# A change to a kernel

A Trainium2 kernel in raw Bass. Each change is traced through the code before it is run; then its result is given, and at the end why.

## The inputs

From the reference program:

~~~python
kernel_name = 'mk_vit_tower_cls_d1_tok_img1024_r4_1208ae'
~~~

The reference program's inputs, by name, type and shape:

~~~text
x: float32 [8, 64, 256, 4]
cls_tok: float32 [1, 1, 256]
L0_tok_Wq_w: float32 [64, 64]
L0_tok_Wq_b: float32 [64]
L0_tok_Wk_w: float32 [64, 64]
L0_tok_Wk_b: float32 [64]
L0_tok_Wv_w: float32 [64, 64]
L0_tok_Wv_b: float32 [64]
L0_tok_w_bias: float32 [256, 256]
L0_tok_out_w: float32 [256, 256]
L0_tok_out_b: float32 [256]
L0_tok_ln_g: float32 [256]
L0_tok_ln_b: float32 [256]
L0_tok_local_mask: bool [256, 256]
L0_attn_w_qkv: float32 [256, 3072]
L0_attn_reattn_w: float32 [16, 16]
L0_attn_ln_gamma: float32 [16]
L0_attn_ln_beta: float32 [16]
L0_attn_w_out: float32 [1024, 256]
L0_attn_b_out: float32 [256]
L0_ffn_w_gate: float32 [1024, 256]
L0_ffn_w_up: float32 [1024, 256]
L0_ffn_w_down: float32 [256, 1024]
~~~

## The kernel

This version passes the check below. Parts that the changes do not touch are left out, as marked.

~~~python
from contextlib import ExitStack
import concourse.bass as bass
from concourse import mybir
F32 = mybir.dt.float32
BF16 = mybir.dt.bfloat16
U8 = mybir.dt.uint8
U32 = mybir.dt.uint32
ALU = mybir.AluOpType
ACT = mybir.ActivationFunctionType
AX = mybir.AxisListType.X
P = 128
B = 8
T = 256
TT = T // P
# ... lines 15 to 17 left out
H = 16
DH = 64
HP = H // 2
INNER = H * DH
QG = 8
IB = P // QG
GH = 4
NGRP = H // GH
AW = T + 2
CQ, ONE = P, P + 1
NMIX = TT * 2 * 2
NO = HP // 2
# ... lines 30 to 46 left out
        self.sem, self.n = sem, len(steps)
        self.order = {s: i + 1 for i, s in enumerate(steps)}
        assert len(self.order) == self.n
    def at(self, b, step):
        return b * self.n + self.order[step]
    def before(self, b, step):
        return b * self.n + self.order[step] - 1
def is_(b, n):
    return isinstance(b, int) and b == n
def build(nc, t):
    with ExitStack() as ctx:
        def sb(name, shape, dt=F32):
            return ctx.enter_context(nc.sbuf_tensor(name, shape, dt))
        def sem(name):
            return ctx.enter_context(nc.semaphore(name))
        def stage(name, steps):
            return Stage(sem(name), steps)
        ident = sb("ident", [P, P])
        ident_bf = sb("ident_bf", [P, P], BF16)
        ones = sb("ones", [P, P])
# ... lines 67 to 72 stand in the diff
        b_kv = sb("b_kv", [P, 2 * P])
        ew_t = sb("ew_t", [P, TT, T])
# ... lines 75 to 106 left out
        qz = sb("qz", [P, 2, 2, T])
        kt = sb("kt", [P, 2, T])
        nsck = sb("nsck", [P, H, TT])
        mx = sb("mx", [P, H, TT])
        nb = sb("nb", [P, H, TT])
        sums = sb("sums", [P, H, TT])
        dck = sb("dck", [P, H, TT])
        eck = sb("eck", [P, H, TT])
        tot = sb("tot", [P, H, TT])
        rr = sb("rr", [P, H, TT])
        pck = sb("pck", [P, TT, H])
        pst = sb("pst", [P, 2, GH, TT, T])
        sqc = sb("sqc", [H, T + 1])
        mq = sb("mq", [H, 1])
        nq = sb("nq", [H, 1])
# ... lines 122 to 124 left out
        pckt = sb("pckt", [H, T + 1])
        pg = sb("pg", [P, TT * IB, T])
# ... lines 127 to 135 stand in the diff
        qln = sb("qln", [P, TT])
        qy0 = sb("qy0", [P, TT])
# ... lines 138 to 142 left out
        cvar = s257
        ack = sb("ack", [H + 1, T + 1])
# ... lines 145 to 150 left out
        st_f = sb("st_f", [P, TT, 6])
# ... lines 152 to 171 left out
        bank = [big[2][:, 0:512], big[2][:, 512:1024]]\
# ... lines 173 to 183 left out
        s_sh = [sem("s_sh0"), sem("s_sh1")]
        s_out = sem("s_out")
        def ffn_stages(tag, tiles):
# ... lines 187 to 201 stand in the diff
        setup_act = stage("setup_act", ["ew"])
        setup_pe = stage("setup_pe", ["ct", "q", "k", "tot", "v", "z"])
        setup_pool = stage("setup_pool", ["crs"] + [(x, i) for i in range(3) for x in ("r", "w", "c")])
        pairs, grps, mixes = range(HP), range(NGRP), range(NMIX)
        pe_a = stage("pe_a", [("kv", 0), ("kv", 1), "q", "den", "num", "h", "xt"])
        act_a = stage("act_a", [("ek", 0), ("ek", 1), "tanh", "xt"])
        dve_a = stage("dve_a", [("kv", 0), ("kv", 1), "rd", "t", "y", "h1", ("st", 0), ("st", 1), ("ag", 0),
                                ("ag", 1), "ve", ("n", 0), ("n", 1), ("st2", 0), ("st2", 1), ("ag2", 0),
                                ("ag2", 1), "ve2", ("n2", 0), ("n2", 1)])
# ... lines 211 to 225 stand in the diff
        pool_s = stage("pool_s", ["pcc"])
        r_order, sq_order, a_order = [], [("sq", 0)], [("v", 0)]
        for n in mixes:
            r_order += [("r", n)] + {2: ["ca"], 3: ["cv"]}.get(n, [])
# ... lines 230 to 237 stand in the diff
        act_o = stage("act_o", o_steps)
        dve_o = stage("dve_o", [("ob", g) for g in range(NO)] + [("h3", 0), ("h3", 1)])
        pool_o = stage("pool_o", ["oc", "ac"])
        pe_v = stage("pe_v", [(tt, hf) for tt in range(TT) for hf in range(2)])
        act_v = stage("act_v", [(tt, hf) for tt in range(TT) for hf in range(2)])
        ff = ffn_stages("f", TT)
# ... lines 244 to 248 left out
        mix_rep, mix16, kd = y0[:, 0, 0:H], y0[0:H, 0, 16:16 + H], y0[:, 0, 32:32 + QG]
# ... lines 250 to 276 left out
        def _(sp):
# ... lines 278 to 284 left out
            def regroup(b):
                for g in grps:
                    if g == 0:
                        if is_(b, 0):
                            sp.wait_ge(setup_pe.sem, setup_pe.at(0, "z"))
# ... lines 290 to 296 stand in the diff
                                         pst[:, g % 2, j, it, :]).then_inc(s_sh[g % 2], 16)
            def store(b):
                for tt in range(TT):
                    sp.wait_ge(ff["dve"].sem, ff["dve"].at(b, ("o", tt)))
                    sp.dma_start(out_d[b, 1 + tt * P:1 + (tt + 1) * P, :], h3[:, tt, :]).then_inc(s_out, 16)
            def iteration(b, do_scores, do_mixer):
                if do_scores:
# ... lines 304 to 328 left out
        def _(pe):
            mm = nc.tensor.matmul
            def mixer_qkv(b):
# ... lines 332 to 337 left out
                if not is_(b, 0):
                    pe.wait_ge(dve_s.sem, dve_s.at(b - 1, "pckt"))
                for c in range(MC):
                    last = mm(bank[2][:, c * T:(c + 1) * T], w_q_tok[:], xt[:, c, :], start=True, stop=True)
                last.then_inc(pe_a.sem, 1)
# ... lines 343 to 348 stand in the diff
                    for c in range(MC):
# ... lines 350 to 353 left out
            def mixer_out(b):
                pe.wait_ge(dve_a.sem, dve_a.at(b, "y"))
                pe.wait_ge(act_a.sem, act_a.at(b, "tanh"))
                if not is_(b, 0) and not is_(b, 1):
                    pe.wait_ge(dve_o.sem, dve_o.at(b - 2, ("h3", 1)))
                for tt in range(TT):
                    for c in range(MC):
                        last = mm(bank[2][:, tt * M:(tt + 1) * M], yt[:, c, tt * P:(tt + 1) * P],
                                  tok_out_w[:, c, :], start=(c == 0), stop=(c == MC - 1))
                last.then_inc(pe_a.sem, 1)
            def mixer_turn(b):
                for tt in range(TT):
                    pe.wait_ge(dve_a.sem, dve_a.at(b, ("n2", tt)))
                    if tt == 0 and not is_(b, 0):
                        pe.wait_ge(dve_r.sem, dve_r.at(b - 1, "ca"))
# ... lines 369 to 372 left out
            def scores(b):
# ... lines 374 to 384 left out
                last.then_inc(pe_s.sem, 1)
# ... lines 386 to 392 stand in the diff
                            pe.wait_ge(setup_dve.sem, setup_dve.at(0, "z"))
# ... lines 394 to 397 left out
                                      xnt[:, c, :], start=(c == 0), stop=(c == MC - 1))
# ... lines 399 to 405 stand in the diff
                        pe.wait_ge(dve_r.sem, dve_r.at(b - 1, ("a", NMIX - 2 + p)))
                    for j in range(2):
                        for it in range(TT):
                            last = mm(big[p % 2][:, (j * TT + it) * T:(j * TT + it + 1) * T],
                                      qz[:, p % 2, j, it * P:(it + 1) * P], kt[:, p % 2, :],
                                      start=True, stop=True)
                    last.then_inc(pe_s.sem, 1)
# ... lines 413 to 417 left out
            def turn_class(b):
                pe.wait_ge(dve_s.sem, dve_s.at(b, ("pck", NGRP - 1)))
                pe.wait_ge(dve_s.sem, dve_s.at(b, "sq"))
                for it in range(TT):
                    last = nc.tensor.transpose(bank[2][0:H, it * P:(it + 1) * P], pck[:, it, :], ident[:])
                last.then_inc(pe_s.sem, 1)
            def mix_class(b):
                pe.wait_ge(dve_s.sem, dve_s.at(b, "pckt"))
# ... lines 426 to 461 left out
                        pe.wait_ge(dve_r.sem, dve_r.at(b, "cvc"))
# ... lines 463 to 471 left out
            def attend(b, it, g):
                cols = slice(0, P + 2) if it == 0 else mixed(it)
                n = cols.stop - cols.start
                if g == 0:
                    pe.wait_ge(dve_r.sem, dve_r.at(b, ("a", NMIX // 2 * (it + 1) - 1)))
                    if it == 0:
                        if is_(b, 0):
                            pe.wait_ge(setup_dve.sem, setup_dve.at(0, "one_col"))
                        pe.wait_ge(act_v.sem, act_v.at(b, (1, 1)))
                    elif not is_(b, B - 1) and not is_(b, B - 2):
                        pe.wait_ge(dve_a.sem, dve_a.at(b + 2, ("kv", 1)))
                if g >= 2:
                    pe.wait_ge(act_o.sem, act_o.at(b, ("o", it, g - 2)))
                elif (it, g) == (0, 1) and not is_(b, B - 1):
                    pe.wait_ge(act_a.sem, act_a.at(b + 1, "xt"))
                for q in range(2):
                    for j in range(2):
                        h = 4 * g + 2 * q + j
                        for jt in range(TT):
                            last = mm(o_bank(it, g)[j * DH:(j + 1) * DH, q * T:q * T + n],
                                      v[:, jt, h * DH:(h + 1) * DH], an[:, jt, h, cols],
                                      start=(jt == 0), stop=(jt == TT - 1))
                last.then_inc(pe_o.sem, 1)
            def project(b, it):
                pe.wait_ge(act_o.sem, act_o.at(b, ("o", it, NO - 1)))
                if it == 1 and not is_(b, B - 1):
                    pe.wait_ge(dve_s.sem, dve_s.at(b + 1, "pckt"))
                    if not is_(b, B - 2):
                        pe.wait_ge(act_a.sem, act_a.at(b + 2, "tanh"))
                dst = bank[2][:, it * M:(it + 1) * M]
                for p in range(HP):
                    mm(dst, ot[:, p, in_ot(it)], w_out[:, p, :], start=(p == 0), stop=False)
                mm(dst, ack[:, it * P:(it + 1) * P], z_cls[:], start=False, stop=True).then_inc(pe_o.sem, 1)
            def ffn(b, st, rows, tiles):
                def turn_x(tt):
                    if tt:
                        pe.wait_ge(st["dve"].sem, st["dve"].at(b, ("hh", tt - 1)))
# ... lines 509 to 515 stand in the diff
                                                   xq[0:rows, tt, c * P:(c + 1) * P], ident_bf[0:rows, 0:rows])
                    last.then_inc(st["pe"].sem, 1)
                def gate_up(tt):
                    pe.wait_ge(st["act"].sem, st["act"].at(b, ("xt", tt)))
# ... lines 520 to 525 stand in the diff
                                          w[:, c, hf * 512:(hf + 1) * 512], start=(c == 0), stop=(c == MC - 1))
                    last.then_inc(st["pe"].sem, 1)
                def turn_h(tt):
# ... lines 529 to 531 left out
                    elif st is fc:
                        pe.wait_ge(ff["dve"].sem, ff["dve"].at(B - 1, ("o", 1)))
# ... lines 534 to 537 left out
                def down(tt):
                    pe.wait_ge(st["act"].sem, st["act"].at(b, ("ht", tt)))
                    for k in range(FK):
                        last = mm(bank[3][0:rows, 0:M], hqt[:, k, 0:rows], w_down[:, k, :],
                                  start=(k == 0), stop=(k == FK - 1))
                    last.then_inc(st["pe"].sem, 1)
                return turn_x, gate_up, turn_h, down
            def setup_turn_class():
                pe.wait_ge(setup_dve.sem, setup_dve.at(0, "cn"))
                for c in range(MC):
                    last = nc.tensor.transpose(bank[3][:, c * P:(c + 1) * P], cls_norm[:, c * P:(c + 1) * P], ident[:])
                last.then_inc(setup_pe.sem, 1)
            def setup_class_qk():
                pe.wait_ge(s_w, 16 * len(SETUP_SP))
                pe.wait_ge(setup_dve.sem, setup_dve.at(0, "ct"))
# ... lines 553 to 573 left out
            def iteration(b, do_scores, do_mixer):
# ... lines 575 to 592 left out
                project(b, 0)
                if do_scores:
                    scores(b + 1)
                turn_x, gate_up, turn_h, down = ffn(b, ff, P, TT)
                turn_x(0)
                gate_up(0)
                if do_scores:
# ... lines 600 to 618 stand in the diff
                turn_h(1)
                down(1)
# ... lines 621 to 624 left out
            mixer_out(0)
# ... lines 626 to 645 left out
            turn_x, gate_up, turn_h, down = ffn(0, fc, B, 1)
# ... lines 647 to 651 left out
        def _(act):
            A = nc.scalar.activation
            def mixer_tanh(b):
                act.wait_ge(pe_a.sem, pe_a.at(b, "q"))
                if is_(b, 0):
                    act.wait_ge(setup_dve.sem, setup_dve.at(0, "hbq"))
                else:
                    act.wait_ge(dve_a.sem, dve_a.at(b - 1, "y"))
                A(th[:], bank[2][:, :].rearrange("p (c l) -> p c l", c=MC), ACT.Tanh, bias=half_bq[:, 0:1],
                  scale=0.5).then_inc(act_a.sem, 1)
            def mixer_exp(b):
                for st in range(TT):
                    act.wait_ge(dve_a.sem, dve_a.at(b, ("kv", st)))
                    A(kv[:, st, :, 0, :], kv[:, st, :, 0, :], ACT.Exp).then_inc(act_a.sem, 1)
            def mixer_turned(b):
                act.wait_ge(pe_a.sem, pe_a.at(b, "xt"))
                if not is_(b, 0):
                    act.wait_ge(pe_s.sem, pe_s.at(b - 1, ("s", HP - 1)))
                    act.wait_ge(pool_x.sem, pool_x.at(b - 1, "xnv"))
                A(xnt[:], bank[2][:, :].rearrange("p (c l) -> p c l", c=MC), ACT.Copy).then_inc(act_a.sem, 1)
            def scores(b):
# ... lines 673 to 679 stand in the diff
                    if p < HP - 1:
                        q(p + 1)
                    act.wait_ge(dve_s.sem, dve_s.at(b, ("nb", p)))
                    if p % 2 == 0 and not (is_(b, 0) and g < 2):
                        act.wait_ge(s_sh[g % 2], 16 * GH * TT * (b * 2 + g // 2))
                    for j in range(2):
                        for it in range(TT):
                            h = 2 * p + j
                            last = A(pst[:, g % 2, h % GH, it, :],
                                     big[p % 2][:, (j * TT + it) * T:(j * TT + it + 1) * T], ACT.Exp,
                                     bias=nb[:, h, it:it + 1], scale=SCALE, accum_out=sums[:, h, it:it + 1])
                    last.then_inc(act_s.sem, 1)
                    if p % 2:
# ... lines 693 to 702 stand in the diff
                    act.wait_ge(pe_r.sem, pe_r.at(b, ("r", n)))
                    if n < 2 and not is_(b, 0):
                        act.wait_ge(ff["dve"].sem, ff["dve"].at(b - 1, ("r2", 1)))
                    A(sqb[:, n % 2, :], big[n % 3][:, :], ACT.Square, scale=0.25).then_inc(act_r.sem, 1)
                square(0)
                for n in mixes:
                    if n < NMIX - 1:
                        square(n + 1)
                    act.wait_ge(dve_r.sem, dve_r.at(b, ("v", n)))
                    if n == 0 and is_(b, 0):
                        act.wait_ge(setup_pool.sem, setup_pool.at(0, ("r", 2)))
                    A(y0[:, n % 2, :], var[:, n % 2, :], ACT.Ln, bias=eps_re[:, 0:1]).then_inc(act_r.sem, 1)
                    act.wait_ge(act_r.sem, act_r.at(b, ("ln", n)))
                    A(y0[:, n % 2, :], y0[:, n % 2, :], ACT.Exp, scale=-0.5).then_inc(act_r.sem, 1)
                    if n == 0:
                        act.wait_ge(pe_r.sem, pe_r.at(b, "ca"))
                        A(s32[:], bank[2][:, 0:TT * H].rearrange("p (t g) -> p t g", t=TT), ACT.Square, scale=0.25)\
                            .then_inc(act_r.sem, 1)
                        A(s257, bank[2][0:H, 64:64 + T + 1], ACT.Square, scale=0.25).then_inc(act_r.sem, 1)
                        values(b, 0, 0)
                    elif n == 2:
                        act.wait_ge(dve_r.sem, dve_r.at(b, "qv"))
                        A(qln[:], qvar[:], ACT.Ln, bias=eps_re[:, 0:1]).then_inc(act_r.sem, 1)
                        act.wait_ge(act_r.sem, act_r.at(b, "qln"))
                        A(qy0[:], qln[:], ACT.Exp, scale=-0.5).then_inc(act_r.sem, 1)
                        act.wait_ge(dve_r.sem, dve_r.at(b, "cvc"))
# ... lines 729 to 744 left out
            def attend(b, it, g):
                act.wait_ge(pe_o.sem, pe_o.at(b, ("o", it, g)))
                if it == 0:
                    act.wait_ge(dve_o.sem, dve_o.at(b, ("ob", g)))
                if g == 0 and not is_(b, 0):
                    act.wait_ge(pool_o.sem, pool_o.at(b - 1, "oc"))
                    act.wait_ge(pe_o.sem, pe_o.at(b - 1, ("out", it)))
                dst = slice(0, P + 1) if it == 0 else in_ot(it)
                n = dst.stop - dst.start
                for q in range(2):
                    p = 2 * g + q
                    last = A(ot[:, p, dst], o_bank(it, g)[:, q * T:q * T + n], ACT.Identity, bias=obias[:, p:p + 1],
                             scale=gamma[:, p:p + 1])
                last.then_inc(act_o.sem, 1)
            def values(b, tt, hf):
                if (tt, hf) == (0, 0) and not is_(b, 0):
                    act.wait_ge(pe_o.sem, pe_o.at(b - 1, ("o", 1, NO - 1)))
                act.wait_ge(pe_v.sem, pe_v.at(b, (tt, hf)))
                A(v[:, tt, hf * 512:(hf + 1) * 512], bank[3][:, :], ACT.Copy).then_inc(act_v.sem, 1)
            def ffn_x(b, st, rows, tt):
                act.wait_ge(st["pe"].sem, st["pe"].at(b, ("xt", tt)))
                A(xqt[:, :, tt * P:tt * P + rows],
                  big0_bf[:, 0:MC * P].rearrange("p (c l) -> p c l", c=MC)[:, :, 0:rows],
                  ACT.Copy).then_inc(st["act"].sem, 1)
# ... lines 769 to 772 left out
            def ffn_h(b, st, rows, tt):
                act.wait_ge(st["pe"].sem, st["pe"].at(b, ("ht", tt)))
                if tt:
                    act.wait_ge(st["pe"].sem, st["pe"].at(b, ("dn", tt - 1)))
                A(hqt[:, :, 0:rows], bank3_bf[:, 0:FK * P].rearrange("p (k l) -> p k l", k=FK)[:, :, 0:rows],
                  ACT.Copy).then_inc(st["act"].sem, 1)
            def iteration(b, do_scores, do_mixer):
                mix(b, do_scores)
                if do_scores:
                    scores(b + 1)
                ffn_x(b, ff, P, 0)
                ffn_tanh(b, ff, P, 0)
# ... lines 785 to 795 stand in the diff
            for dst, src in SETUP_ACT:
# ... lines 797 to 799 left out
            act.wait_ge(setup_dve.sem, setup_dve.at(0, "wb"))
            A(ew_t[:], ew_t[:], ACT.Exp).then_inc(setup_act.sem, 1)
# ... lines 802 to 816 left out
        def _(dve):
            V = nc.vector
            def rsqrt_step(b, st, waits, names, var_ap, y_ap, w_ap, out_ap):
                dve.wait_ge(*waits)
                V.scalar_tensor_tensor(out=w_ap, in0=y_ap, scalar=-0.5, in1=y_ap, op0=ALU.mult, op1=ALU.mult)\
                    .then_inc(st.sem, 1)
                dve.wait_ge(st.sem, st.at(b, names[0]))
                V.scalar_tensor_tensor(out=w_ap, in0=var_ap, scalar=EPS_RE, in1=w_ap, op0=ALU.add, op1=ALU.mult)\
                    .then_inc(st.sem, 1)
                dve.wait_ge(st.sem, st.at(b, names[1]))
                V.scalar_tensor_tensor(out=out_ap, in0=w_ap, scalar=1.5, in1=y_ap, op0=ALU.add, op1=ALU.mult)\
                    .then_inc(st.sem, 1)
# ... lines 829 to 854 left out
            def mixer_y(b):
                th_f, yt_f = th[:].rearrange("p c l -> p (c l)"), yt[:].rearrange("p c l -> p (c l)")
                dve.wait_ge(pe_a.sem, pe_a.at(b, "den"))
                if not is_(b, 0):
                    dve.wait_ge(pe_a.sem, pe_a.at(b - 1, "h"))
                V.reciprocal(yt_f, bank[0][:, :]).then_inc(dve_a.sem, 1)
                dve.wait_ge(dve_a.sem, dve_a.at(b, "rd"))
                dve.wait_ge(act_a.sem, act_a.at(b, "tanh"))
                V.scalar_tensor_tensor(out=th_f, in0=th_f, scalar=1.0, in1=yt_f, op0=ALU.add, op1=ALU.mult)\
                    .then_inc(dve_a.sem, 1)
                dve.wait_ge(dve_a.sem, dve_a.at(b, "t"))
                dve.wait_ge(pe_a.sem, pe_a.at(b, "num"))
                V.scalar_tensor_tensor(out=yt_f, in0=th_f, scalar=0.5, in1=bank[1][:, :], op0=ALU.mult,
                                       op1=ALU.mult).then_inc(dve_a.sem, 1)
            def mixer_out(b):
                dve.wait_ge(pe_a.sem, pe_a.at(b, "h"))
                dve.wait_ge(pool_a.sem, pool_a.at(b, "res"))
                if not is_(b, 0):
                    dve.wait_ge(pool_h.sem, pool_h.at(b - 1, "hold"))
                V.tensor_tensor(h2[:].rearrange("p t m -> p (t m)"), bank[2][:, :],
                                xr[:].rearrange("p t m -> p (t m)"), ALU.add).then_inc(dve_a.sem, 1)
                dve.wait_ge(dve_a.sem, dve_a.at(b, "h1"))
                norm_stats(b, dve_a, h2, P, range(TT), st_a, mv_a, ve_a, ("st", "ag", "ve"))
                norm_apply(b, dve_a, h2, h2, P, range(TT), mv_a, rs_a, pool_a, "rs")
# ... lines 879 to 881 left out
            def mixer_norm(b):
                norm_apply(b, dve_a, h2, xn, P, range(TT), mv_a, rs_a, pool_a, "rs2")
            def scores(b, between={}):
                dve.wait_ge(pe_s.sem, pe_s.at(b, "class"))
                V.tensor_scalar(nsck[:].rearrange("p h t -> p t h"),
                                bank[2][:, 0:TT * H].rearrange("p (t h) -> p t h", t=TT), -SCALE, None, ALU.mult)\
                    .then_inc(dve_s.sem, 1)
                V.tensor_copy(sqc[:, 0:T], bank[2][0:H, 64:64 + T]).then_inc(dve_s.sem, 1)
                dve.wait_ge(dve_s.sem, dve_s.at(b, "sq"))
# ... lines 891 to 899 stand in the diff
                    V.tensor_tensor(tot[:, hs, :], sums[:, hs, :], eck[:, hs, :], ALU.add).then_inc(dve_s.sem, 1)
                    dve.wait_ge(dve_s.sem, dve_s.at(b, ("tot", g)))
                    V.reciprocal(rr[:, hs, :], tot[:, hs, :]).then_inc(dve_s.sem, 1)
                    dve.wait_ge(dve_s.sem, dve_s.at(b, ("r", g)))
                    if g == 0 and not is_(b, 0):
# ... lines 905 to 920 stand in the diff
                        .then_inc(dve_s.sem, 1)
                    dve.wait_ge(dve_s.sem, dve_s.at(b, ("mx", p)))
                    V.scalar_tensor_tensor(out=nb[:, hs, :], in0=mx[:, hs, :], scalar=-SCALE, in1=nsck[:, hs, :],
                                           op0=ALU.mult, op1=ALU.min).then_inc(dve_s.sem, 1)
                    if p % 2:
                        g = slice(p // 2 * GH, (p // 2 + 1) * GH)
                        dve.wait_ge(dve_s.sem, dve_s.at(b, ("nb", p)))
                        V.tensor_tensor(dck[:, g, :], nb[:, g, :], nsck[:, g, :], ALU.subtract)\
                            .then_inc(dve_s.sem, 1)
# ... lines 930 to 934 left out
                dve.wait_ge(act_s.sem, act_s.at(b, "eq"))
                V.reciprocal(rq[:, 0:1], sumq[:, 0:1]).then_inc(dve_s.sem, 1)
                dve.wait_ge(dve_s.sem, dve_s.at(b, "rq"))
                V.tensor_scalar(pq[:], pq[:], rq[:, 0:1], None, ALU.mult).then_inc(dve_s.sem, 1)
                dve.wait_ge(pe_s.sem, pe_s.at(b, "pt"))
                V.tensor_copy(pckt[:, 0:T], bank[2][0:H, 0:T]).then_inc(dve_s.sem, 1)
            def mix(b, do_scores):
                def variance(n):
                    dve.wait_ge(act_r.sem, act_r.at(b, ("sq", n)))
                    V.reduce_sum(var[:, n % 2, :].rearrange("p (i k) -> p i k", k=QG),
                                 sqb[:, n % 2, :].rearrange("p (i g k) -> p i k g", g=H, k=QG), AX)\
                        .then_inc(dve_r.sem, 1)
                def class_parts():
                    rsqrt_step(b, dve_r, (act_r.sem, act_r.at(b, "qex")), ("qn1", "qn2"), qvar[:], qy0[:], qw[:], qrs[:])
                    rsqrt_step(b, dve_r, (act_r.sem, act_r.at(b, "cex")), ("cn1", "cn2"), cvar, cln, cw, cw)
                    dve.wait_ge(dve_r.sem, dve_r.at(b, "cn3"))
                    if not is_(b, 0):
                        dve.wait_ge(pool_o.sem, pool_o.at(b - 1, "ac"))
                    V.tensor_tensor(an[:, :, :, CQ], bank[2][:, 0:TT * H].rearrange("p (t g) -> p t g", t=TT),
                                    qrs[:].unsqueeze(2).to_broadcast([P, TT, H]), ALU.mult).then_inc(dve_r.sem, 1)
                    V.tensor_tensor(ack[0:H, :], bank[2][0:H, 64:64 + T + 1], cw, ALU.mult).then_inc(dve_r.sem, 1)
                variance(0)
                for n in mixes:
# ... lines 958 to 967 stand in the diff
                            dve.wait_ge(pe_o.sem, pe_o.at(b - 1, ("out", 1)))
                        else:
                            dve.wait_ge(setup_pool.sem, setup_pool.at(0, ("c", 2)))
                            V.memset(an[:, :, :, ONE], 1.0).then_inc(setup_dve.sem, 1)
# ... lines 972 to 992 stand in the diff
                if g == 0 and not is_(b, 0):
                    dve.wait_ge(act_o.sem, act_o.at(b - 1, ("o", 1, NO - 1)))
                V.tensor_tensor(obias[:, 2 * g:2 * g + 2],
                                o_bank(0, g)[:, :].rearrange("p (q l) -> p q l", q=2)[:, :, ONE],
                                beta[:, 2 * g:2 * g + 2], ALU.mult).then_inc(dve_o.sem, 1)
            def project(b, it):
                dve.wait_ge(pe_o.sem, pe_o.at(b, ("out", it)))
                if it == 0:
                    dve.wait_ge(pool_h.sem, pool_h.at(b, "hold"))
                    if not is_(b, 0):
                        dve.wait_ge(s_out, 16 * TT * b)
                V.tensor_tensor(h3[:, it, :], bank[2][:, it * M:(it + 1) * M], hold[:, it, :], ALU.add)\
                    .then_inc(dve_o.sem, 1)
# ... lines 1006 to 1042 left out
            def ffn_h(b, st, rows, tt, between=None):
                s, r, c = st["dve"], slice(0, rows), slice(tt, tt + 1)
                w = sqb[r, tt, :]
                dve.wait_ge(st["act"].sem, st["act"].at(b, ("tanh", tt)))
# ... lines 1047 to 1056 stand in the diff
                dve.wait_ge(s.sem, s.at(b, ("th", tt)))
                V.reciprocal(s2[r, c], hm[r, c]).then_inc(s.sem, 1)
# ... lines 1059 to 1063 left out
                V.tensor_scalar(w, w, s2u[r, c], ROUND, ALU.mult, ALU.add).then_inc(s.sem, 1)
# ... lines 1065 to 1068 left out
            def ffn_out(b, st, rows, tt):
                s, r = st["dve"], slice(0, rows)
                dve.wait_ge(st["pe"].sem, st["pe"].at(b, ("dn", tt)))
                V.scalar_tensor_tensor(out=h3[r, tt, :], in0=bank[3][r, 0:M], scalar=cd[r, tt:tt + 1],
                                       in1=h3[r, tt, :], op0=ALU.mult, op1=ALU.add).then_inc(s.sem, 1)
            def iteration(b, do_scores, do_mixer):
                mix(b, do_scores)
                h3_0 = dve_o.sem, dve_o.at(b, ("h3", 0))
                if do_scores:
                    scores(b + 1, {0: lambda: ffn_stats(b, ff, P, 0, h3_0), 1: lambda: ffn_norm(b, ff, P, 0),
                                   3: lambda: ffn_quant(b, ff, P, 0)})
                else:
                    ffn_x(b, ff, P, 0, h3_0)
                if do_mixer:
# ... lines 1083 to 1096 stand in the diff
                ins.then_inc(s.sem, 1)
            def done(step):
                dve.wait_ge(s.sem, s.at(0, step))
            then(V.memset(qz[:], 0.0))
# ... lines 1101 to 1106 stand in the diff
            then(V.bn_stats(st_f[:, 0, :], cls_row[:]))
            done("cst")
            then(V.bn_aggr(mv_f[:, 0, :], st_f[:, 0, :]))
            done("cag")
            then(V.tensor_scalar(ve_f[:, 0:1], mv_f[:, 0, 1:2], EPS_LN, None, ALU.add))
            dve.wait_ge(s_w2, 16 * len(SETUP_ACT))
            then(V.tensor_tensor(ew_t[:], ew_t[:], mask_raw, ALU.mult))
# ... lines 1114 to 1116 left out
            dve.wait_ge(setup_pe.sem, setup_pe.at(0, "ct"))
# ... lines 1118 to 1194 left out
        def _(pool):
            G = nc.gpsimd
# ... lines 1197 to 1215 left out
            def mixer_out(b):
                power(b, pool_a, dve_a, ve_a, rs_a, P, slice(0, TT), "ve")
                pool.wait_ge(dve_a.sem, dve_a.at(b, ("n", 1)))
                G.tensor_tensor(h2[:], h2[:], tok_g[:].unsqueeze(1).to_broadcast([P, TT, M]), ALU.mult)\
                    .then_inc(pool_a.sem, 1)
                pool.wait_ge(pool_a.sem, pool_a.at(b, "g"))
                G.tensor_tensor(h2[:], h2[:], tok_b[:].unsqueeze(1).to_broadcast([P, TT, M]), ALU.add)\
                    .then_inc(pool_a.sem, 1)
            def mixer_norm(b):
                power(b, pool_a, dve_a, ve_a, rs_a, P, slice(0, TT), "ve2")
            def copy_xn(b):
                pool.wait_ge(act_a.sem, act_a.at(b, "xt"))
                if not is_(b, 0):
                    pool.wait_ge(pe_v.sem, pe_v.at(b - 1, (TT - 1, 1)))
# ... lines 1230 to 1235 stand in the diff
                    pool.wait_ge(dve_o.sem, dve_o.at(b - 1, ("h3", 1)))
                else:
                    pool.wait_ge(setup_pe.sem, setup_pe.at(0, "ct"))
                copy_after_wait(hold[:], h2[:]).then_inc(pool_h.sem, 1)
            def class_probability(b):
                pool.wait_ge(dve_s.sem, dve_s.at(b, "pq"))
                if not is_(b, 0):
                    pool.wait_ge(pe_r.sem, pe_r.at(b - 1, "ca"))
                copy_after_wait(pckt[:, T:T + 1], pq[:, T:T + 1]).then_inc(pool_s.sem, 1)
            def class_columns(b):
                pool.wait_ge(act_o.sem, act_o.at(b, ("o", 0, NO - 1)))
                pool.wait_ge(dve_r.sem, dve_r.at(b, "ca"))
                copy_after_wait(idle[:], neg_half[:])
# ... lines 1249 to 1256 stand in the diff
                if do_scores:
                    class_probability(b + 1)
                if do_mixer:
                    residual(b + 2)
                    mixer_values(b + 2)
                if do_scores:
# ... lines 1263 to 1266 left out
            pool.wait_ge(setup_dve.sem, setup_dve.at(0, "cve"))
            G.tensor_tensor(rs_f[:, 0:1], ve_f[:, 0:1], neg_half[:, 0:1], ALU.pow).then_inc(setup_pool.sem, 1)
# ... lines 1269 to 1274 left out
            for i, w in enumerate((w_gate, w_up, w_down)):
# ... lines 1276 to 1278 left out
                G.tensor_scalar(raw[i], raw[i], -ROUND, 1.0, ALU.add, ALU.mult).then_inc(setup_pool.sem, 1)
# ... lines 1280 to 1293 left out
def kernel(**inputs):
# ... lines 1295 to 1309 left out
    arrays = {
# ... lines 1311 to 1315 left out
        "b_q_tok": np.tile(x["L0_tok_Wq_b"], 2).reshape(P, 1),
        "b_kv_tok": np.concatenate([np.tile(x["L0_tok_Wk_b"], 2), np.tile(x["L0_tok_Wv_b"], 2)]),
# ... lines 1318 to 1322 left out
        "mix_rep": np.repeat(x["L0_attn_reattn_w"], QG, axis=0), "mix16": x["L0_attn_reattn_w"],
        "gamma": np.repeat(x["L0_attn_ln_gamma"], DH).reshape(HP, P).T,
        "beta": np.repeat(x["L0_attn_ln_beta"], DH).reshape(HP, P).T,
        "w_out": chunks(x["L0_attn_w_out"]).reshape(P, HP, M), "b_out": x["L0_attn_b_out"].reshape(1, M),
        "gate_t": chunks(x["L0_ffn_w_gate"].T).reshape(P, 8, T),
# ... lines 1328 to 1334 stand in the diff
    arrays = {k: np.ascontiguousarray(a) for k, a in arrays.items()}
# ... lines 1336 to 1342 left out
~~~

## The check

Each version is built for the chip and then run in the instruction-level simulator with its race detector on. The run must end, and the outputs must be finite and agree with the reference within bounds. A version can fail by a data race, a semaphore race, a deadlock, NaN or inf, wrong values, a read of memory that it has not written, or a refusal by the build. The simulator fills memory that was never written with NaN and refuses most reads of bytes that still belong to an earlier tile.

## Change 1, to the kernel above

~~~diff
--- before.py
+++ after.py
@@ -67,6 +67,7 @@
         neg_half = sb("neg_half", [P, 2])
         idle = sb("idle", [P, 2])
         eps_re = sb("eps_re", [P, 1])
+        half = sb("half", [P, 1])
         w_q_tok = sb("w_q_tok", [P, P])
         w_kv_tok = sb("w_kv_tok", [P, 2 * P])
         half_bq = sb("half_bq", [P, 1])
@@ -127,9 +128,9 @@
         sqb = sb("sqb", [P, 2, 1024])
         var = sb("var", [P, 2, 64])
         y0 = sb("y0", [P, 2, 64])
-        nwt = sb("nwt", [P, 64])
-        nww = sb("nww", [P, 64])
-        rstd = sb("rstd", [P, 64])
+        nwx = sb("nwx", [P, 2, 64])
+        nww = sb("nww", [P, 2, 64])
+        rstd = sb("rstd", [P, 2, 64])
         an = sb("an", [P, TT, H, AW])
         s32 = sb("s32", [P, TT, H])
         qvar = sb("qvar", [P, TT])
@@ -187,15 +188,13 @@
             each = range(tiles)
             x_part = ["st", "ag", "ve", "n", "am", "amc", "sx", "sxs", "cg", "cgh", "cu", "cgu", "q1", "q2"]
             h_part = ["t", "hh", "ah", "th", "s2", "s2u", "cd", "r1", "r2"]
-            order = [(x, 0) for x in x_part + h_part] + [(x, tt) for tt in each[1:] for x in x_part]\
-                + [("o", 0)] + [(x, tt) for tt in each[1:] for x in h_part + ["o"]]
             return dict(
                 pe=stage(f"pe_{tag}", [(x, tt) for tt in each for x in ("xt", "gu", "ht", "dn")]),
                 act=stage(f"act_{tag}", [(x, tt) for tt in each for x in ("xt", "tanh", "ht")]),
-                dve=stage(f"dve_{tag}", order),
+                dve=stage(f"dve_{tag}", [(x, tt) for tt in each for x in x_part + h_part + ["o"]]),
                 pool=stage(f"pool_{tag}", [("rs", tt) for tt in each]))
         setup_dve = stage("setup_dve", [
-            "qz", "ones", "nh", "er", "ack", "hbq", "cst", "cag", "cve", "wb", "cn", "ct",
+            "qz", "ones", "nh", "er", "half", "ack", "hbq", "cst", "cag", "cve", "wb", "cn", "ct",
             "rm", "rms", "ctr", "mix", "rm16", "rms16", "ctr16", ("abs", 0), ("abs", 1), ("abs", 2),
             "mean", "meanc", "wsc", "qc", "kc", ("ukp", 0), ("uk", 0), ("ukp", 1), ("uk", 1), ("uqp", 0),
             ("uq", 0), ("uqp", 1), ("uq", 1), "scp", "scr", "scd", "scc", "vg", "vb", "vbt", "z", "one_col"])
@@ -211,15 +210,17 @@
         pool_a = stage("pool_a", ["res", ("ekv", 0), ("ekv", 1), "rs", "g", "b", "rs2"])
         pool_h = stage("pool_h", ["hold"])
         pool_x = stage("pool_x", ["xnv"])
+        pool_r = stage("pool_r", [(x, n) for n in mixes for x in ("x", "hx", "yy", "w")])
         pe_s = stage("pe_s", ["class", ("qk", 0)]
                      + [x for p in pairs for x in ([("qk", p + 1)] if p < HP - 1 else []) + [("s", p)]] + ["pt"])
         act_s = stage("act_s", [("q", 0)] + [x for p in pairs for x in
-                      ([("q", p + 1)] if p < HP - 1 else []) + [("e", p)] + ([("eck", p // 2)] if p % 2 else [])]
-                      + ["eq"])
+                      ([("q", p + 1)] if p < HP - 1 else []) + [("e", p)] + ([("eck", p // 2)] if p % 2 else [])
+                      + ([("n", p // 2 - 1)] if p and p % 2 == 0 else [])]
+                      + ["eq", ("n", NGRP - 1)])
         finish = ["tot", "r", "pck", "p"]
-        dve_s = stage("dve_s", ["sck", "sq", "mq", "nq", ("k", 0)]
+        dve_s = stage("dve_s", ["sck", "sq", "mq", "nq"]
                       + [x for p in pairs for x in
-                         ([("k", p + 1)] if p < HP - 1 else []) + [("mx", p), ("nb", p)]
+                         [("mx", p), ("nb", p)]
                          + ([("d", p // 2)] if p % 2 else [])
                          + ([(f, p // 2 - 1) for f in finish] if p and p % 2 == 0 else [])]
                       + [(f, NGRP - 1) for f in finish] + ["rq", "pq", "pckt"])
@@ -230,8 +231,8 @@
             sq_order += ([("sq", n + 1)] if n < NMIX - 1 else []) + [("ln", n), ("ex", n)]\
                 + {0: ["qs", "cs"], 2: ["qln", "qex", "cln", "cex"]}.get(n, [])
             a_order += ([("v", n + 1)] if n < NMIX - 1 else [])\
-                + (["qn1", "qn2", "qn3", "cn1", "cn2", "cn3", "qa", "ca"] if n == 3 else [])\
-                + [(x, n) for x in ("n1", "n2", "n3", "a")] + {0: ["qv"], 1: ["cvc"]}.get(n, [])
+                + {1: ["cvc"], 3: ["qn1", "qn2", "qn3", "cn1", "cn2", "cn3", "qa", "ca"]}.get(n, [])\
+                + [("n3", n), ("a", n)] + {0: ["qv"]}.get(n, [])
         pe_r, act_r, dve_r = stage("pe_r", r_order), stage("act_r", sq_order), stage("dve_r", a_order)
         o_steps = [("o", it, g) for it in range(TT) for g in range(NO)]
         pe_o = stage("pe_o", o_steps[:NO] + [("out", 0)] + o_steps[NO:] + [("out", 1)])
@@ -290,7 +291,7 @@
                         else:
                             sp.wait_ge(pe_r.sem, pe_r.at(b - 1, ("r", NMIX - 1)))
                     sp.wait_ge(dve_s.sem, dve_s.at(b, ("p", g)))
-                    for j in range(GH):
+                    for j in range(GH - 1):
                         for it in range(TT):
                             h = g * GH + j
                             sp.dma_start(pg[h * QG:(h + 1) * QG, it * IB:(it + 1) * IB, :],
@@ -343,6 +344,8 @@
             def mixer_sums(b):
                 pe.wait_ge(act_a.sem, act_a.at(b, ("ek", 1)))
                 pe.wait_ge(dve_a.sem, dve_a.at(b, ("kv", 1)))
+                if not is_(b, 0) and not is_(b, 1):
+                    pe.wait_ge(act_o.sem, act_o.at(b - 2, ("o", 1, NO - 1)))
                 for two in range(2):
                     if two:
                         pe.wait_ge(pool_a.sem, pool_a.at(b, ("ekv", 1)))
@@ -386,7 +389,6 @@
                 def qk(p):
                     if p >= 2:
                         pe.wait_ge(act_s.sem, act_s.at(b, ("q", p - 2)))
-                        pe.wait_ge(dve_s.sem, dve_s.at(b, ("k", p - 2)))
                     elif p == 1:
                         pe.wait_ge(dve_s.sem, dve_s.at(b, "sq"))
                         if is_(b, 0):
@@ -399,7 +401,6 @@
                     last.then_inc(pe_s.sem, 1)
                 def dots(p):
                     pe.wait_ge(act_s.sem, act_s.at(b, ("q", p)))
-                    pe.wait_ge(dve_s.sem, dve_s.at(b, ("k", p)))
                     if p >= 2:
                         pe.wait_ge(act_s.sem, act_s.at(b, ("e", p - 2)))
                     elif not is_(b, 0):
@@ -509,7 +510,7 @@
                     elif st is fc:
                         pe.wait_ge(ff["dve"].sem, ff["dve"].at(B - 1, ("hh", 1)))
                     elif not is_(b, B - 1):
-                        pe.wait_ge(act_s.sem, act_s.at(b + 1, ("e", HP - 1)))
+                        pe.wait_ge(act_s.sem, act_s.at(b + 1, ("e", HP - 2)))
                     pe.wait_ge(st["dve"].sem, st["dve"].at(b, ("q2", tt)))
                     for c in range(MC):
                         last = nc.tensor.transpose(big0_bf[:, c * P:c * P + rows],
@@ -520,6 +521,8 @@
                     if st is ff and tt == 0 and is_(b, 0):
                         pe.wait_ge(setup_pool.sem, setup_pool.at(0, ("c", 2)))
                     for k, w in enumerate((w_gate, w_up)):
+                        if k and st is ff and tt == 0 and not is_(b, B - 1):
+                            pe.wait_ge(act_s.sem, act_s.at(b + 1, ("e", HP - 1)))
                         for hf in range(2):
                             for c in range(MC):
                                 last = mm(big[k][0:rows, hf * 512:(hf + 1) * 512], xqt[:, c, tt * P:tt * P + rows],
@@ -600,19 +603,17 @@
                     turn_class(b + 1)
                 if do_mixer:
                     mixer_qkv(b + 2)
-                attend(b, 1, 0)
-                attend(b, 1, 1)
+                for g in range(NO):
+                    attend(b, 1, g)
                 turn_h(0)
-                attend(b, 1, 2)
-                attend(b, 1, 3)
-                project(b, 1)
-                down(0)
                 if do_mixer:
                     mixer_sums(b + 2)
+                down(0)
+                project(b, 1)
+                if do_mixer:
+                    mixer_out(b + 2)
                 turn_x(1)
                 gate_up(1)
-                if do_mixer:
-                    mixer_out(b + 2)
                 if do_scores:
                     mix_heads(b + 1, 0)
                     mix_heads(b + 1, 1)
@@ -673,7 +674,21 @@
                 def q(p):
                     act.wait_ge(pe_s.sem, pe_s.at(b, ("qk", p)))
                     A(qz[0:DH, p % 2, 0, :], bank[2 * (p % 2)][0:DH, 0:T], ACT.Copy)
-                    A(qz[DH:P, p % 2, 1, :], bank[2 * (p % 2)][DH:P, 0:T], ACT.Copy).then_inc(act_s.sem, 1)
+                    A(qz[DH:P, p % 2, 1, :], bank[2 * (p % 2)][DH:P, 0:T], ACT.Copy)
+                    A(kt[:, p % 2, :], bank[2 * (p % 2) + 1][:, 0:T], ACT.Copy).then_inc(act_s.sem, 1)
+                def normalise(g):
+                    act.wait_ge(dve_s.sem, dve_s.at(b, ("r", g)))
+                    h = (g + 1) * GH - 1
+                    for it in range(TT):
+                        last = A(pst[:, g % 2, GH - 1, it, :], pst[:, g % 2, GH - 1, it, :], ACT.Copy,
+                                 scale=rr[:, h, it:it + 1])
+                    last.then_inc(act_s.sem, 1)
+                    act.wait_ge(act_s.sem, act_s.at(b, ("n", g)))
+                    if g == 0 and is_(b, 0):
+                        act.wait_ge(setup_pe.sem, setup_pe.at(0, "z"))
+                    for it in range(TT):
+                        act.dma_start(pg[h * QG:(h + 1) * QG, it * IB:(it + 1) * IB, :],
+                                      pst[:, g % 2, GH - 1, it, :]).then_inc(s_sh[g % 2], 16)
                 q(0)
                 for p in pairs:
                     g = p // 2
@@ -693,10 +708,13 @@
                         act.wait_ge(dve_s.sem, dve_s.at(b, ("d", g)))
                         hs = slice(g * GH, (g + 1) * GH)
                         A(eck[:, hs, :], dck[:, hs, :], ACT.Exp).then_inc(act_s.sem, 1)
+                    elif p:
+                        normalise(g - 1)
                 act.wait_ge(dve_s.sem, dve_s.at(b, "nq"))
                 if not is_(b, 0):
                     act.wait_ge(pe_r.sem, pe_r.at(b - 1, "ca"))
                 A(pq[:], sqc[:], ACT.Exp, bias=nq[:, 0:1], scale=SCALE, accum_out=sumq[:, 0:1]).then_inc(act_s.sem, 1)
+                normalise(NGRP - 1)
             def mix(b, do_scores):
                 nc.scalar.preload_act_table_set("natural_log_exp_and_others")
                 def square(n):
@@ -785,11 +803,9 @@
                 if do_mixer:
                     mixer_exp(b + 2)
                     mixer_tanh(b + 2)
-                attend(b, 1, 0)
-                attend(b, 1, 1)
+                for g in range(NO):
+                    attend(b, 1, g)
                 ffn_h(b, ff, P, 0)
-                attend(b, 1, 2)
-                attend(b, 1, 3)
                 ffn_x(b, ff, P, 1)
                 ffn_tanh(b, ff, P, 1)
                 ffn_h(b, ff, P, 1)
@@ -891,9 +907,6 @@
                 V.reduce_max(mq[:, 0:1], sqc[:], AX).then_inc(dve_s.sem, 1)
                 dve.wait_ge(dve_s.sem, dve_s.at(b, "mq"))
                 V.tensor_scalar(nq[:, 0:1], mq[:, 0:1], -SCALE, None, ALU.mult).then_inc(dve_s.sem, 1)
-                def k(p):
-                    dve.wait_ge(pe_s.sem, pe_s.at(b, ("qk", p)))
-                    V.tensor_copy(kt[:, p % 2, :], bank[2 * (p % 2) + 1][:, 0:T]).then_inc(dve_s.sem, 1)
                 def finish_group(g):
                     hs = slice(g * GH, (g + 1) * GH)
                     dve.wait_ge(act_s.sem, act_s.at(b, ("eck", g)))
@@ -905,16 +918,13 @@
                         dve.wait_ge(pe_s.sem, pe_s.at(b - 1, "pt"))
                     V.tensor_tensor(pck[:, :, hs].rearrange("p t h -> p h t"), eck[:, hs, :], rr[:, hs, :],
                                     ALU.mult).then_inc(dve_s.sem, 1)
-                    for j in range(GH):
+                    for j in range(GH - 1):
                         for it in range(TT):
                             h = g * GH + j
                             last = V.tensor_scalar(pst[:, g % 2, j, it, :], pst[:, g % 2, j, it, :],
                                                    rr[:, h, it:it + 1], None, ALU.mult)
                     last.then_inc(dve_s.sem, 1)
-                k(0)
                 for p in pairs:
-                    if p < HP - 1:
-                        k(p + 1)
                     hs = slice(2 * p, 2 * p + 2)
                     dve.wait_ge(pe_s.sem, pe_s.at(b, ("s", p)))
                     V.reduce_max(mx[:, hs, :], big[p % 2][:, :].rearrange("p (h t l) -> p h t l", h=2, t=TT), AX)\
@@ -958,10 +968,14 @@
                     it, jt, hf = group(n)
                     if n < NMIX - 1:
                         variance(n + 1)
-                    if n == 3:
+                    if n == 1:
+                        dve.wait_ge(pe_r.sem, pe_r.at(b, "cv"))
+                        V.tensor_copy(cvar, bank[3][0:H, 0:T + 1]).then_inc(dve_r.sem, 1)
+                    elif n == 3:
                         class_parts()
-                    rsqrt_step(b, dve_r, (act_r.sem, act_r.at(b, ("ex", n))), (("n1", n), ("n2", n)),
-                               var[:, n % 2, :], y0[:, n % 2, :], nww[:], rstd[:])
+                    dve.wait_ge(pool_r.sem, pool_r.at(b, ("w", n)))
+                    V.scalar_tensor_tensor(out=rstd[:, n % 2, :], in0=nww[:, n % 2, :], scalar=-1.5, in1=y0[:, n % 2, :],
+                                           op0=ALU.add, op1=ALU.mult).then_inc(dve_r.sem, 1)
                     dve.wait_ge(dve_r.sem, dve_r.at(b, ("n3", n)))
                     if n == 0:
                         if not is_(b, 0):
@@ -972,21 +986,20 @@
                     dst = an[:, jt, :, mixed(it)].rearrange("p g (k i) -> p g k i", k=QG)
                     V.tensor_tensor(dst[:, :, :, hf * 8:(hf + 1) * 8],
                                     big[n % 3][:, :].rearrange("p (i g k) -> p g k i", g=H, k=QG),
-                                    rstd[:].rearrange("p (i k) -> p k i", k=QG).unsqueeze(1)
+                                    rstd[:, n % 2, :].rearrange("p (i k) -> p k i", k=QG).unsqueeze(1)
                                     .to_broadcast([P, H, QG, 8]), ALU.mult).then_inc(dve_r.sem, 1)
                     if n == 0:
                         dve.wait_ge(act_r.sem, act_r.at(b, "qs"))
                         V.reduce_sum(qvar[:], s32[:], AX).then_inc(dve_r.sem, 1)
                         if do_scores:
                             mixer_stats(b + 1)
-                    elif n == 1:
-                        dve.wait_ge(pe_r.sem, pe_r.at(b, "cv"))
-                        V.tensor_copy(cvar, bank[3][0:H, 0:T + 1]).then_inc(dve_r.sem, 1)
-                        if do_scores:
-                            mixer_norm(b + 1)
-                    elif n in (4, 5, 6):
+                    elif n == 1 and do_scores:
+                        mixer_norm(b + 1)
+                    elif n in (4, 5):
                         value_sums(b, n - 4)
-                value_sums(b, 3)
+                    elif n == 6:
+                        value_sums(b, 2)
+                        value_sums(b, 3)
                 project(b, 0)
             def value_sums(b, g):
                 dve.wait_ge(pe_o.sem, pe_o.at(b, ("o", 0, g)))
@@ -1047,10 +1060,11 @@
                 V.scalar_tensor_tensor(out=w, in0=w, scalar=1.0, in1=big[0][r, :], op0=ALU.add, op1=ALU.mult)\
                     .then_inc(s.sem, 1)
                 dve.wait_ge(s.sem, s.at(b, ("t", tt)))
+                if between:
+                    between()
+                    dve.wait_ge(s.sem, s.at(b, ("t", tt)))
                 V.tensor_tensor(w, big[1][r, :], w, ALU.mult).then_inc(s.sem, 1)
                 dve.wait_ge(s.sem, s.at(b, ("hh", tt)))
-                if between:
-                    between()
                 V.tensor_reduce(ah[r, c], w, AX, ALU.max, apply_absolute_value=True).then_inc(s.sem, 1)
                 dve.wait_ge(s.sem, s.at(b, ("ah", tt)))
                 V.tensor_scalar(hm[r, c], ah[r, c], cgu[r, c], QEPS, ALU.mult, ALU.max).then_inc(s.sem, 1)
@@ -1083,14 +1097,14 @@
                     ffn_h(b, ff, P, 0, lambda: mixer_in(b + 2))
                 else:
                     ffn_h(b, ff, P, 0)
+                if do_mixer:
+                    mixer_y(b + 2)
+                ffn_out(b, ff, P, 0)
                 project(b, 1)
                 ffn_x(b, ff, P, 1, (dve_o.sem, dve_o.at(b, ("h3", 1))))
-                ffn_out(b, ff, P, 0)
-                if do_mixer:
-                    mixer_y(b + 2)
-                ffn_h(b, ff, P, 1)
                 if do_mixer:
                     mixer_out(b + 2)
+                ffn_h(b, ff, P, 1)
                 ffn_out(b, ff, P, 1)
             s = setup_dve
             def then(ins):
@@ -1101,6 +1115,7 @@
             then(V.memset(ones[:], 1.0))
             then(V.memset(neg_half[:], -0.5))
             then(V.memset(eps_re[:], EPS_RE))
+            then(V.memset(half[:], 0.5))
             then(V.memset(ack[:], 1.0))
             dve.wait_ge(s_w1, 16 * len(SETUP_MIXER))
             then(V.tensor_scalar(half_bq[:], half_bq[:], 0.5, None, ALU.mult))
@@ -1230,6 +1245,17 @@
                 else:
                     pool.wait_ge(setup_pe.sem, setup_pe.at(0, "v"))
                 copy_after_wait(xnv[:], xnt[:]).then_inc(pool_x.sem, 1)
+            def newton(b, n):
+                x, w, y = nwx[:, n % 2, :], nww[:, n % 2, :], y0[:, n % 2, :]
+                pool.wait_ge(dve_r.sem, dve_r.at(b, ("v", n)))
+                G.tensor_tensor(x, var[:, n % 2, :], eps_re[:, 0:1].to_broadcast([P, 64]), ALU.add)\
+                    .then_inc(pool_r.sem, 1)
+                pool.wait_ge(pool_r.sem, pool_r.at(b, ("x", n)))
+                G.tensor_tensor(x, x, half[:, 0:1].to_broadcast([P, 64]), ALU.mult).then_inc(pool_r.sem, 1)
+                pool.wait_ge(act_r.sem, act_r.at(b, ("ex", n)))
+                G.tensor_tensor(w, y, y, ALU.mult).then_inc(pool_r.sem, 1)
+                pool.wait_ge(pool_r.sem, pool_r.at(b, ("yy", n)))
+                G.tensor_tensor(w, x, w, ALU.mult).then_inc(pool_r.sem, 1)
             def keep(b):
                 pool.wait_ge(pool_a.sem, pool_a.at(b, "b"))
                 if not is_(b, 0):
@@ -1249,8 +1275,11 @@
                 G.tensor_copy(otc[:, :, bass.ds(b, 1)], ot[:, :, CQ:CQ + 1]).then_inc(pool_o.sem, 1)
                 G.tensor_copy(ackc[:, bass.ds(b, 1)], ack[:, T:T + 1]).then_inc(pool_o.sem, 1)
             def iteration(b, do_scores, do_mixer):
+                for n in mixes:
+                    newton(b, n)
+                    if n == 0 and do_scores:
+                        mixer_norm(b + 1)
                 if do_scores:
-                    mixer_norm(b + 1)
                     copy_xn(b + 1)
                 class_columns(b)
                 power(b, ff["pool"], ff["dve"], ve_f, rs_f, P, slice(0, 1), ("ve", 0))
@@ -1328,7 +1357,7 @@
         "up_t": chunks(x["L0_ffn_w_up"].T).reshape(P, 8, T),
         "down_t": chunks(x["L0_ffn_w_down"].T).reshape(P, 8, T),
         "ident": np.eye(P, dtype=f32), "ident_bf": np.eye(P).astype(mybir.dt.np(BF16)),
-        "kd": (np.arange(P)[:, None] % QG == np.arange(QG)).astype(f32),
+        "kd": -(np.arange(P)[:, None] % QG == np.arange(QG)).astype(f32),
         "sel": (2 * np.arange(HP)[None, :, None] + head[:, None, None] == np.arange(H)).astype(f32),
         "last_row": (np.arange(H + 1) == H).astype(f32).reshape(1, H + 1),
     }
~~~

### Trace

1. Hunks in order.
- Tiles: `half` [P,1] is new. `nwt` goes, `nwx` [P,2,64] comes, and `nww` and `rstd` get two slots.
- Stage lists: `dve_f` becomes linear per tile. `setup_dve` gains "half". `pool_r` has 4 steps for each of 8 mixes. `act_s` gains ("n", g). `dve_s` loses ("k", p). `dve_r` loses n1/n2 and moves "cvc" before n3(1).
- SP: `regroup` sends 3 of 4 heads.
- PE: `mixer_sums` gains an act_o wait; `qk`/`dots` lose the k waits; `turn_x` waits on e(6); `gate_up` adds a wait on e(7). The iteration order changes: attends, turn_h(0), sums, down(0), project, mixer_out, turn_x(1).
- ACT: copies `kt`, scales the fourth head and issues its DMAs. Its attends become contiguous.
- DVE: no k copies, 3 heads, one rsqrt op, value_sums 2 and 3 at n=6, `between` earlier, and the tail reordered.
- Pool: `newton` is new and mixer_norm follows newton(0). Host: `kd` is negated.

2. Do the step lists match the code? ACT scores at p=0 issues q0, q1, e0. p=1 issues q2, e1, eck0. p=2 issues q3, e2, then normalise(0), which is n0. p=7 issues e7, eck3, then eq, n3. The list gives the same. DVE mix issues v0; then v1, n3, a, qv; then v2, cvc, n3, a; n=3 issues v4, the eight class steps, n3, a. That matches `a_order`. Pool issues x, hx, yy, w per n. `half` is memset after `eps_re` and before `ack`, as listed. DVE ffn now runs ffn_h(0), ffn_out(0), ffn_x(1), ffn_h(1), ffn_out(1), the linear list.

3. Who fills all 16 rows-of-8 of `pg`? SP sends j=0..2 (6 DMAs) and ACT sends j=3 (2 DMAs), both on `s_sh[g % 2]`. That is 8*16=128 per group, equal to `16 * GH * TT`. Could a threshold of 128k be met by a mixture? Group g+2's SP DMAs need ("p", g+2), which follows ACT's exp of that group, which follows ACT's own wait for 128k; ACT's DMAs come later still. Every increment of the next round is therefore behind the completed round. The Trainium skill's DMA page warns about two in-flight DMAs sharing a semaphore; here only full totals are awaited, so the warning is met.

4. Is ACT's write of `pg` ordered after its old readers? At b=0, g=0 it waits on setup_pe "z", as SP does. For b>0 it has no wait of its own, but square(7) in mix(b-1) waited `pe_r.at(b, ("r", n))` with n=7, the value SP uses. Could the z wait hang the prologue? PE's qk(1) at b=0 waits setup_dve "z", while ACT reaches normalise(0) only at p=2, after s(2). PE is past its own z work if that DVE step depends on it; the z lines are left out, but the dependency is what the names give.

5. Fourth head data: the exp writes pst[...,3,...] at p=2g+1. normalise waits ("r", g), which follows eck(g), which follows e(2g+1). The DMA waits ("n", g). The next exp into that slot waits s_sh. `rr` is rewritten in the next batch only after eck(b+1,g), behind n(b,g) on ACT. DVE touches j<3 only. Does ACT waiting r(0) at p=2 cross DVE? DVE needs s(2), then nb(2), then finish_group(0) needing eck(0), already issued. No cycle. For g=3, DVE reaches finish_group(3) after eck(3).

6. `kt` on ACT: the increment sits on the last of three copies, after both qz copies. Is a single wait enough for dots(p)? ACT is strict FIFO and the last increment follows the earlier ones. Overwriting kt[p%2] waits qk(p), which PE issues after s(p-2). Bank reuse by qk(p) waits q(p-2), which now covers both banks. turn_class on bank 2 waits pck(3), which is behind q(7).

7. turn_x(0) on big[0] waits e(6). Pair 6 uses big[0] and pair 7 big[1]; mx(6) precedes nb(6) and e(6). gate_up k=1 writes big[1] after e(7). For tile 1, turn_x waits hh(0), the last reader of big[1], still in place though `between` moved ahead of it.

8. Newton hazards. newton(n) writes nwx and nww slot n%2 after v(n). v(n) is issued in DVE trip n-1, after n3(n-2) and a(n-2). For n=2: n3(0) precedes v(2). var[n%2] is rewritten by v(n) after DVE waited w(n-2), which is behind x(n-2) and ex(n-2). ACT's Ln into y0[n%2] waits v(n), behind n3(n-2), behind w(n-2). At n=7, and at n=0 of the next batch, the same chain holds. On Pool each read of a preceding Pool result waits: x before hx, and yy (past hx) before the final product. No PSUM operand is used. `half` and `eps_re` are covered by the wait on v(0), later on DVE than setup.

9. Sign: Pool gives w = 0.5(var+eps)y². DVE gives (w-1.5)y, the negative of the old value. `kd` negated makes the mixing matrix, and so `big[n]`, negative; the square hides it and the product in `an` is positive again. Class columns use qrs and cw from the unchanged `rsqrt_step`. Does kd feed anything else? The lines that read it are left out. Its [P, QG] pattern beside `mix_rep` fits only the replicated matrix, while the class path has `mix16`.

10. Pool order: newton(0), then mixer_norm(b+1) waiting ve2, from DVE mixer_stats after a(0). DVE then waits w(1), which follows mixer_norm. rs2 arrives before DVE's mixer_norm at n=1. No cycle. "cvc" before a(1): PE's cv comes after r(3) in `r_order`, and r(3) needs big[0] from a(0), not a(1). ACT's cs is issued at n=0. It closes.

11. value_sums(3) inside n=6: it needs o(0,3), which needs ACT's o(0,1), which needs ob(1), done at n=5. ACT may be as far as ln(7), which needs v(7), issued at the start of trip 6. PE r(7) needs only a(4) for its bank. ACT's placement lines are left out; its printed mix waits name v, never a(6).

12. Tail order. mixer_sums(b+2) writes banks 0 and 1, and its new wait is act_o(b, ("o",1,3)), the last reader. DVE runs ffn_h(0), mixer_y (den, num), ffn_out(0) (dn0), project(1) (out1), ffn_x(1), mixer_out (h), ffn_h(1). PE runs sums, down(0), project(1), mixer_out (waits h3(1), y), turn_x(1). The two sequences agree. project(1) on bank 2 waits pckt(b+1) and tanh(b+2), and mixer_out waits h3(1). DVE's mixer_out waits hold(b+1), whose keep needs h3(b,1), earlier on DVE than mixer_out.

13. Legality: ACT Copy with a [P,1] scale is within func(scale*in+bias), where the skill's ScalarE page allows pointer scales. ACT may issue HWDGE copies. SBUF growth is about 0.8 KiB.

14. Weighing: the riskiest new access is ACT's own DMA into `pg`, closed by ACT's wait on r(7) in square and by setup_pe "z" at b=0. Second is the kd sign, whose consumer is unseen. No fault was found, so a pass is forecast.

Verdict before the run: it passes the check (chance of passing: 85 in 100).

### Result

The version passed the check.

## Why change 1 passed

A near version failed with a data race:

~~~text
RaceCondition: Single-core race (core 0)
READ(st_f) without proper synchronization with prior op WRITE(st_f) which is DVE instruction #286, but this READ is only synchronized with DVE instructions through #285.
Prior Instruction I-3817 : DVE BNStats wait:S[dve_o]>=6 out=[dt.float32@st_f_set+6:[[12, 128], [1, 6]]] in=[dt.float32@h3_set+256:[[512, 128], [1, 256]]]  update:S[dve_f]++1
Current Instruction I-3820 : DVE BNStatsAggregate out=[dt.float32@mv_f_set+2:[[4, 128], [1, 2]]] in=[dt.float32@st_f_set+6:[[12, 128], [1, 6]]]  update:S[dve_f]++1
~~~

From that version to this one:

~~~diff
--- before.py
+++ after.py
@@ -189,10 +189,8 @@
             x_part = ["st", "ag", "ve", "n", "am", "amc", "sx", "sxs", "cg", "cgh", "cu", "cgu", "q1", "q2"]
             h_part = ["t", "hh", "ah", "th", "s2", "s2u", "cd", "r1", "r2"]
-            order = [(x, 0) for x in x_part + h_part] + [(x, tt) for tt in each[1:] for x in x_part]\
-                + [("o", 0)] + [(x, tt) for tt in each[1:] for x in h_part + ["o"]]
             return dict(
                 pe=stage(f"pe_{tag}", [(x, tt) for tt in each for x in ("xt", "gu", "ht", "dn")]),
                 act=stage(f"act_{tag}", [(x, tt) for tt in each for x in ("xt", "tanh", "ht")]),
-                dve=stage(f"dve_{tag}", order),
+                dve=stage(f"dve_{tag}", [(x, tt) for tt in each for x in x_part + h_part + ["o"]]),
                 pool=stage(f"pool_{tag}", [("rs", tt) for tt in each]))
         setup_dve = stage("setup_dve", [
~~~

The easiest place to break was the numbering of `dve_f`. `Stage.at` returns a step's position in its list, while each instruction only adds one, so the list must follow the issue order. The change issues `ffn_out(b, ff, P, 0)` before `ffn_x(b, ff, P, 1, ...)`. The new list `[(x, tt) for tt in each for x in x_part + h_part + ["o"]]` agrees: 14 + 9 steps, then ("o", 0) = 24, ("st", 1) = 25, ("ag", 1) = 26.

The near version kept `order`, where ("st", 1) = 24 and ("o", 0) comes after the second x_part. With the new issue order, the 24th increment in batch 0 comes from `ffn_out` of tile 0. A wait for ("st", 1) is then met before BNStats has finished. The message shows this: BNStatsAggregate reads `st_f` at offset 6, synchronized only through #285, while BNStats is #286. The body of `norm_stats` is not printed, so its exact wait is inferred.

Before the change, `ffn_x` of tile 1 was issued ahead of `ffn_out` of tile 0, which fitted `order`. The deciding rule comes from the code (`Stage`) and the message. The VectorE page adds that DRAIN does not make a same-engine read-after-write safe. The near version's effect on a chip is not run.

The trace in hindsight. The forecast was right. Step 2 decided it: it set the DVE calls ffn_h(0), ffn_out(0), ffn_x(1), ffn_h(1), ffn_out(1) against the linear list, though without counting 24 and 25. Steps 4, 9 and 11 rested in part on left-out lines: what setup "z" depends on, who reads `kd`, and where ACT and PE place `attend(b, 0, g)` in the mix. The pass settles these for the simulator: no deadlock arose, and the negated `kd` gave values within bounds.

To carry over. When a change swaps two calls that increment one counting semaphore, recount the stage list against the new issue order; one step out of place lets a wait be met by the instruction before the intended one.
